# A change to a kernel

A Trainium2 kernel in raw Bass. Each change is traced through the code before it is run; then its result is given, and at the end why.

## The inputs

From the reference program:

~~~python
kernel_name = 'mk_sandwich_d1_jaxref_r4_2db92d'
_drawn_inputs = setup_inputs
def setup_inputs(seed: int=0):
    np.random.seed(seed)
    _w = jnp.asarray
    def _L0_attn_setup():
        import jax, jax.numpy as jnp
        import numpy as np
        DIM = 256
        EPS = 1e-05
        def _layernorm(x, w, b):
            mu = jnp.mean(x, axis=-1, keepdims=True)
            var = jnp.mean(jnp.square(x - mu), axis=-1, keepdims=True)
            return (x - mu) * jax.lax.rsqrt(var + EPS) * w + b
        key = jax.random.key(seed)
        ks = jax.random.split(key, 7)
        C = DIM
        x = jax.random.normal(ks[0], (4, 1024, C), dtype=jnp.float32)
        norm_w = jnp.ones((C,), dtype=jnp.float32)
        norm_b = jnp.zeros((C,), dtype=jnp.float32)
        s = 1.0 / np.sqrt(C)
        qkv_w = jax.random.uniform(ks[1], (3 * C, C), dtype=jnp.float32, minval=-s, maxval=s)
        qkv_b = jax.random.uniform(ks[2], (3 * C,), dtype=jnp.float32, minval=-s, maxval=s)
        proj_w = jax.random.uniform(ks[3], (C, C), dtype=jnp.float32, minval=-s, maxval=s)
        proj_b = jax.random.uniform(ks[4], (C,), dtype=jnp.float32, minval=-s, maxval=s)
        return {'x': x, 'norm_w': norm_w, 'norm_b': norm_b, 'qkv_w': qkv_w, 'qkv_b': qkv_b, 'proj_w': proj_w, 'proj_b': proj_b}
    _L0_attn_in = _L0_attn_setup()
    def _L0_ffn_setup():
        import jax, jax.numpy as jnp
        import numpy as np
        B, M, D = (4, 512, 256)
        N, P = (64, 32)
        key = jax.random.key(seed)
        k1, k2, k3, k4 = jax.random.split(key, 4)
        x = jax.random.normal(k1, (B, M, D), dtype=jnp.float32)
        phi = jax.random.normal(k2, (D, N, P), dtype=jnp.float32) * (1.0 / np.sqrt(D))
        W = jax.random.normal(k3, (N, D, D), dtype=jnp.float32) * (1.0 / np.sqrt(D))
        b = jax.random.normal(k4, (N, D), dtype=jnp.float32) * 0.01
        return {'x': x, 'phi': phi, 'W': W, 'b': b}
    _L0_ffn_in = _L0_ffn_setup()
    _d = {'L0_attn_x': _L0_attn_in['x'], 'L0_attn_norm_w': _L0_attn_in['norm_w'], 'L0_attn_norm_b': _L0_attn_in['norm_b'], 'L0_attn_qkv_w': _L0_attn_in['qkv_w'], 'L0_attn_qkv_b': _L0_attn_in['qkv_b'], 'L0_attn_proj_w': _L0_attn_in['proj_w'], 'L0_attn_proj_b': _L0_attn_in['proj_b'], 'L0_ffn_phi': _L0_ffn_in['phi'], 'L0_ffn_W': _L0_ffn_in['W'], 'L0_ffn_b': _L0_ffn_in['b']}
    _x0 = _d['L0_attn_x']
    _d['L0_attn_x'] = jax.random.normal(jax.random.fold_in(jax.random.key(seed), 1), (2, 2048, 256), dtype=_x0.dtype)
    del _x0
    return _d
def setup_inputs(seed=0):
    import zlib
    import numpy as np
    out = dict(_drawn_inputs(seed))
    spreads = {'L0_attn_norm_w': (1.0, 0.2), 'L0_attn_norm_b': (0.0, 0.1)}
    factors = {'L0_attn_proj_b': 8.0, 'L0_ffn_b': 8.0}
    for name, (base, spread) in spreads.items():
        noise = np.random.default_rng([zlib.crc32(name.encode()), seed]).standard_normal(out[name].shape)
        drawn = base * np.exp(spread * noise) if base else spread * noise
        out[name] = jnp.asarray(drawn.astype(out[name].dtype))
    for name, factor in factors.items():
        out[name] = (out[name] * factor).astype(out[name].dtype)
    return out
~~~

## The kernel

This version passes the check below. Parts that the changes do not touch are left out, as marked.

~~~python
import math
from contextlib import ExitStack
import concourse.bass as bass
from concourse import mybir
F32 = mybir.dt.float32
F16 = mybir.dt.float16
I32 = mybir.dt.int32
ALU = mybir.AluOpType
ACT = mybir.ActivationFunctionType
AX_X = mybir.AxisListType.X
AX_XY = mybir.AxisListType.XY
P = 128
# ... lines 13 to 32 left out
        self.eng, self.sem, self.base, self.n = eng, sem, 0, 0
    def add(self, ins):
        ins.then_inc(self.sem, 1)
        self.n += 1
        return ins
# ... lines 38 to 48 left out
def build(nc, x, norm_w, norm_b, qkv_w, qkv_b, proj_wT, proj_b, phi, ffn_w, ffn_bT, out):
    B, T, C = x.shape
    N, D, _ = ffn_w.shape
    NP = phi.shape[1] * phi.shape[2]
    Q = phi.shape[2]
    NJ = T // P
    K = C // P
    KS = 3 * K
    NB = NP // 512
    NT = NP // P
    TB = 512 // P
    EP = P // Q
    GJ = 4
    XG = B * NJ // GJ
    NG = NJ // GJ
    assert (B, K, TB) == (2, 2, 4)
# ... lines 65 to 71 left out
    with ExitStack() as ctx:
        def sb(name, shape, dt=F32):
            return ctx.enter_context(nc.sbuf_tensor(name, shape, dt))
        def sem(name):
            return ctx.enter_context(nc.semaphore(name))
        xres = sb("xres", [P, B, NJ, C])
        phs = sb("phs", [P, 2, K, NP], F16)
        xx = sb("xx", [P, 2, NJ, C])
# ... lines 80 to 96 left out
        xx16 = xx[:, :, :, :].bitcast(F16)
        xxT = xx16.rearrange("p w j (h k t) -> p w j h k t", h=2, k=K)
        x3n = r_xn[:, 0:B * NJ * C].bitcast(F16).rearrange("p (b j h c) -> p b j h c", b=B, j=NJ, h=2)
        xy = r_y[:, :].rearrange("p (b j c) -> p b j c", b=B, j=NJ)
        yf = r_y[:, :].rearrange("p (b t c) -> p b t c", b=B, t=NT)
        yl0 = r_y[:, :].bitcast(F16).rearrange("p (b t h c) -> p b t h c", b=B, t=NT, h=2)[:, :, :, 0, :]
        yh0 = r_1[:, 4096:6160].bitcast(F16).rearrange("p (b t c) -> p b t c", b=B, t=NT // 2)
        yhl1 = r_xn[:, 4096:8208].bitcast(F16).rearrange("p (b t c) -> p b t c", b=B, t=NT // 2)
        def yh(b, t):
            return yh0[:, b, t, 0:C + 1] if t < NT // 2 else yhl1[:, b, t - NT // 2, 0:C + 1]
        def yl(b, t):
            return yl0[:, b, t] if t < NT // 2 else yhl1[:, b, t - NT // 2, YC:YC + C]
# ... lines 109 to 136 left out
        slT = a.take(2048).rearrange("p (k n b q) -> p k n b q", k=K, n=TB * EP, b=B)
# ... lines 138 to 140 left out
        E1 = a.take(2048)
        ET1 = a.take(2048)
        E0 = r_xn[:, 0:2048]
        eT1 = r_xn[:, 2048:4096].bitcast(F16).rearrange("p (h t m) -> p h t m", h=2, t=NT)
        xdw = xx[:, 1].rearrange("p j c -> p (j c)")
        dB = xdw[:, 0:2048]
        ET0 = xdw[:, 2048:4096]
        Wz = xdw[:, 2048:4096].rearrange("p (n k e) -> p n k e", n=EP, k=K)
        a = Arena(r_2, 6656)
# ... lines 150 to 155 stand in the diff
        fz = a.take(512).rearrange("p (w c) -> p w c", w=2)
        x1_now = a.take(C, F16)
        sm = Arena(small, 700)
        bcol, qbc = sm.take(KS), sm.take(KS)
        wm, pbm = sm.take(K), sm.take(2)
        khalf, half_mean, xhalf = sm.take(1), sm.take(1), sm.take(K * B)
        def per_token():
            return sm.take(B * NJ).rearrange("p (b j) -> p b j", b=B)
        mvx = sm.take(64).rearrange("p (b j s) -> p b j s", b=B, j=NJ)
# ... lines 165 to 171 left out
        sg = sm.take(3)
        isg = sm.take(3)
        epsc = sm.take(1)
        rho = sm.take(1)
# ... lines 176 to 187 left out
        phw = phs[:, :, :, :].rearrange("p h k (q n m) -> p h k q n m", q=EP, n=NB)
# ... lines 189 to 213 left out
        xd_turned, ident16_ready, x1_turned, x1_copied = (
            sem("xd_turned"), sem("ident16_ready"), sem("x1_turned"), sem("x1_copied"))
# ... lines 216 to 225 left out
        ysum_ready, scale_ready, all_scales = sem("ysum_ready"), sem("scale_ready"), sem("all_scales")
# ... lines 227 to 231 left out
        usum_ready = sem("usum_ready")
        el1_pool, yl_pool, stats_read = sem("el1_pool"), sem("yl_pool"), sem("stats_read")
        last_ready = sem("last_ready")
        l_done, m1_ready, m0_ready = sem("l_done"), sem("m1_ready"), sem("m0_ready")
        l_added = sem("l_added")
        m1_masked, m0_masked, m1_folded, m0_folded = (
            sem("m1_masked"), sem("m0_masked"), sem("m1_folded"), sem("m0_folded"))
        E1_ready, E0_ready = sem("E1_ready"), sem("E0_ready")
        E_ready = (E0_ready, E1_ready)
# ... lines 241 to 247 stand in the diff
        dB_loaded, x1_loaded = sem("dB_loaded"), sem("x1_loaded")
        out_stored = [sem(f"out_stored{i}") for i in range(2)]
        y_lots = [(b, 2 * g + h) for g in range(2) for b in (1, 0) for h in range(2)]
        N_PAR = 5
        X_GROUPS = [(0, 0, 2), (0, 2, 2)] + [(b, j, GJ) for b in range(B) for j in range(0, NJ, GJ) if b + j]
        GROUP_OF = {(b, j + i): g for g, (b, j, n) in enumerate(X_GROUPS) for i in range(n)}
        Y_ORDER = [(0, 0), (0, 1), (0, 2), (0, 3), (1, 0), (1, 1), (1, 2), (1, 3), (0, 4), (0, 5), (1, 4), (1, 5), (0, 6), (0, 7), (1, 6), (1, 7)]
        X_ORDER = [(0, 0), (1, 0), (0, 1), (1, 1), (0, 2), (1, 2), (0, 3), (1, 3), (0, 4), (1, 4), (0, 5), (1, 5), (0, 6), (1, 6), (0, 7), (1, 7)]
        Y_AT = {q: i for i, q in enumerate(Y_ORDER)}
# ... lines 257 to 265 left out
        FOLD = [bk[w][:, 288:288 + EP * GJ] for w in range(2)]
# ... lines 267 to 271 left out
        def _(sp):
            def load_x(g):
                b, j, n = X_GROUPS[g]
                sp.dma_start(xres[:, b, j:j + n, :], x_v[:, b, j:j + n, :]).then_inc(x_loaded[g], 16)
            for g in range(NG + 1):
                load_x(g)
            sp.dma_start(w_raw, qkv_w.rearrange("(s p) c -> p s c", p=P)).then_inc(par_loaded, 16)
            sp.dma_start(wbc, norm_w.rearrange("(o c) -> o c", o=1).broadcast_to([P, C])).then_inc(par_loaded, 16)
            sp.dma_start(bbc, norm_b.rearrange("(o c) -> o c", o=1).broadcast_to([P, C])).then_inc(par_loaded, 16)
            sp.dma_start(qbc, qkv_b).then_inc(par_loaded, 16)
            sp.dma_start(wpT, proj_wT.rearrange("(k p) e -> p k e", p=P)).then_inc(par_loaded, 16)
            for g in range(NG + 1, XG + 1):
                load_x(g)
            sp.dma_start(phf, phi_v).then_inc(phi_loaded, 16)
            for w in range(2):
                sp.dma_start(Wt[:, w], w_v[w]).then_inc(W_loaded[w], 16)
            def store_d(nb, j):
                sp.wait_ge(d_copied, nb * NJ + (j + 3))
                for g in range(GJ):
                    sp.dma_start(d_dram[j, :, g, bass.ds(nb * P, P)].rearrange("(q r) m -> r q m", q=EP),
# ... lines 292 to 295 left out
            sp.wait_ge(b_stored, 16)
            for w in range(2):
                sp.dma_start(by[:, w], b_v[w]).then_inc(b_loaded[w], 16)
            sp.wait_ge(xhalf_done, 1)
            sp.dma_start(Wx, w_v[NT - 2]).then_inc(W2_loaded, 16)
            for w in range(2):
                sp.dma_start(byx[:, w], b_v[NT - 2 + w]).then_inc(b23_loaded, 16)
            def load_d(j):
                sp.dma_start(dB, d_dram[bass.ds(j, 1)].rearrange("j p g m -> p (j g m)")).then_inc(dB_loaded, 16)
            def block_io(nb, last):
                for j in range(NJ):
                    store_d(nb, j)
                    if last and j == 9:
                        sp.wait_ge(d_done, nb * NJ + NJ // 2)
                        sp.wait_ge(d_stored[0], nb * (32 * NJ) + 80)
                        load_d(0)
                    q = j // 4
                    if j % 4 == 2:
                        sp.wait_ge(yp_done, (nb - 1) * TB + (q + 1))
                        sp.dma_start(Wt[:, q % 2], w_v[bass.ds((nb - 1) * TB + (q + 2), 1)].rearrange(
                            "t p n k e -> p (t n) k e")).then_inc(W_loaded[q % 2], 16)
                    if j % 4 == 3:
                        sp.wait_ge(y_out, (nb - 1) * TB + (q + 3))
                        sp.dma_start(by[:, q % 2], b_v[bass.ds((nb - 1) * TB + (q + 2), 1)].rearrange(
                            "t p e -> p (t e)")).then_inc(b_loaded[q % 2], 16)
            with sp.Fori(1, NB - 1) as nb:
                block_io(nb, False)
            block_io(NB - 1, True)
            sp.wait_ge(d_done, NB * NJ)
            sp.dma_start(Wz, w_v[NT - 1]).then_inc(W3_loaded, 16)
            def store(b, j, fin):
                wait_apart(sp, fin_ready, fin + 2)
                w = 1 - b
                sp.dma_start(out_v[:, b, bass.ds(j, 1), :].rearrange("p j c -> p (j c)"),
                             fo[:, w, :]).then_inc(out_stored[w], 16)
            for i in range(2):
                sp.wait_ge(d_stored[i], 64 * (NB * NJ // 2) + 16)
# ... lines 333 to 343 stand in the diff
                store(0, j - 3, 2 * j - 4)
                store(1, j - 2, 2 * j - 3)
            store(0, NJ - 3, 2 * NJ - 4)
            store(1, NJ - 2, 2 * NJ - 3)
            store(0, NJ - 2, 2 * NJ - 2)
            for b in (1, 0):
                sp.wait_ge(last_ready, 2 - b)
                sp.dma_start(out_v[:, b, NJ - 1, :], last_fo[:, 1 - b, :]).then_inc(out_stored[1 - b], 16)
            for i in range(2):
                sp.wait_ge(out_stored[i], 16 * (NJ + 1))
        @block.gpsimd
        def _(pool):
# ... lines 356 to 453 left out
            nc.gpsimd.memset(yh0[:, :, :, C:C + 1], 1.0).then_inc(zcol_ready, 1)
            pool.wait_ge(slots_used, NB * NJ + 2)
# ... lines 456 to 460 left out
            def mean(b, seq):
                t = tl[:, 1 - b, :]
                wait_apart(pool, u_copied, seq + 1)
                nc.gpsimd.tensor_scalar(t[:, 2:3], t[:, 0:1], -1.0 / C, 0.0, ALU.mult, ALU.add).then_inc(mean_ready, 1)
            def finish(b, j, seq, n):
                w = 1 - b
                t = tl[:, w, :]
                wait_apart(pool, usq_ready, seq + 3)
# ... lines 469 to 474 left out
                own.add(nc.gpsimd.tensor_tensor(t[:, 7:8], ny[:, bass.ds(j + b * NJ, 1)], t[:, 6:7], ALU.add))
# ... lines 476 to 479 left out
                nc.gpsimd.tensor_tensor(fo[:, w, :], fz[:, w, :],
                                        xres[:, b, bass.ds(j, 1), :].rearrange("p j c -> p (j c)"),
# ... lines 482 to 485 left out
                pool.wait_ge(var_ready, w + 1)
                own.add(nc.gpsimd.tensor_tensor(te[:, w, 1:2], te[:, w, 0:1], mvC[:, w, 1:2], ALU.add))
                own.wait()
                rsqrt(te[:, w, 2:3], te[:, w, 1:2]).then_inc(rstd_ready, 1)
            for h in range(2):
                pool.wait_ge(eh_ready[1], 1 + h)
                t8 = slice(8 * h, 8 * h + 8)
                nc.gpsimd.tensor_tensor(eT1[:, 1, t8, :].rearrange("p t m -> p (t m)"), ET1[:, 1024 * h:1024 * h + 1024],
# ... lines 494 to 505 stand in the diff
            mean(1, 0)
            lo_second(1)
            finish(1, 0, 0, 0)
            mean(0, 1)
            finish(0, 0, 1, 0)
            def comb_pool(j):
                mean(1, 2 * j)
                finish(1, j, 2 * j, j)
                mean(0, 2 * j + 1)
                lo_second(j + 1)
            with pool.Fori(1, NJ - 2) as j:
# ... lines 517 to 525 left out
        def _(act):
# ... lines 527 to 529 left out
            act.sem_inc(ysum_ready, 2)
            def copy(o, i, scale=1.0):
                return nc.scalar.activation(o, i, ACT.Copy, scale=scale)
            def bias_rows():
                act.wait_ge(brow_done, 1)
                copy(b_rows, bk[1][0:N, 0:C]).then_inc(brow_ready, 1)
                act.wait_ge(brow_ready, 1)
                act.dma_start(b_dram, b_rows.unsqueeze(1).broadcast_to([N, Q, C])).then_inc(b_stored, 16)
            def xhat(t):
# ... lines 539 to 542 left out
                nc.scalar.activation(xbuf[:, t % 4, 0:C - 1], xres[:, b, j, 0:C - 1], ACT.Identity,
                                     bias=n1[:, b, j:j + 1], scale=r1[:, b, j:j + 1]).then_inc(xh_ready, 1)
            def xT_copy(p):
                b, j = 2 * p // NJ, 2 * p % NJ
                act.wait_ge(xh_used, 2 * p + 2)
                copy(xx[:, 1 - b, j:j + 2], bk[2 + p % 2][:, :].rearrange("p (j c) -> p j c", j=2)).then_inc(xT_evac, 1)
            def weights_copy():
                act.wait_ge(wprod_done, 1)
                copy(G, bk[0][:, :].rearrange("p (k c) -> p k c", k=K)).then_inc(wprod_evac, 1)
                act.wait_ge(wprod_done, 2)
                copy(U, bk[1][:, :].rearrange("p (k c) -> p k c", k=K)).then_inc(wprod_evac, 1)
            def S_copy(b):
                act.wait_ge(xh_used, NJ * (b + 1))
                copy(S_sb[:, b, 1, P:], psL[:, (2 * b + 1) * 512:(2 * b + 1) * 512 + P]).then_inc(S_evac, 1)
                copy(S_sb[:, b, 0, :], psL[:, 2 * b * 512:2 * b * 512 + C]).then_inc(S_evac, 1)
            def T_copy(b):
                o = (2 * b + 1) * 512 + C
                act.wait_ge(T_done, b + 1)
                copy(S_sb[:, b, 1, 0:P], psL[:, o:o + P]).then_inc(T_evac, 1)
            def R_copy(b):
                act.wait_ge(R_done, b + 1)
                copy(R[:, b], psL[:, 2 * b * 512:(2 * b + 1) * 512].rearrange("p (k c) -> p k c", k=K)).then_inc(R_evac, 1)
            def A_copy(b):
                act.wait_ge(A_done, b + 1)
                copy(A_sb[:, b], psL[:, (2 * b + 1) * 512:(2 * b + 2) * 512].rearrange("p (k c) -> p k c", k=K),
                     scale=1.0 / math.sqrt(C)).then_inc(A_evac, 1)
# ... lines 569 to 579 left out
            def x3_float(b, p):
                act.wait_ge(r3_ready, X_AT[b, p] + 1)
                for t in (2 * p, 2 * p + 1):
                    ins = nc.scalar.activation(xy[:, b, t, :], xres[:, b, t, :], ACT.Identity,
                                               bias=n3[:, b, t:t + 1], scale=r3[:, b, t:t + 1])
                ins.then_inc(x3_ready, 1)
            def x3_hi(b, p):
                t2 = slice(2 * p, 2 * p + 2)
                act.wait_ge(x3_ready, X_AT[b, p] + 1)
                copy(x3n[:, b, t2, 0, :], xy[:, b, t2, :]).then_inc(x3h_ready, 1)
            def xd_hi(p):
                act.wait_ge(xd_turned, p + 1)
                copy(xxT[:, 1, 2 * p:2 * p + 2, 0].rearrange("p j k t -> p j (k t)"),
                     bk[3][:, :].rearrange("p (j c) -> p j c", j=2)).then_inc(xdh_ready, 1)
            def x1_copy(p):
                act.wait_ge(x1_turned, p + 1)
                copy(xx16[:, 0, 2 * p:2 * p + 2].rearrange("p j c -> p (j c)"), X1_BANK[p]).then_inc(x1_copied, 1)
            def tanh(nb, j):
                act.wait_ge(d_done, nb * NJ + (j + 1))
                act.wait_ge(s_split, nb * NJ + (j + 1))
                nc.scalar.activation(tF[:, j % 2, :], bk[j % 2][:, :], ACT.Tanh, scale=khalf).then_inc(t_ready, 1)
            def d_copy(nb, j):
                act.wait_ge(d_stored[j % 2], nb * (32 * NJ) + (64 * (j // 2) + 16))
                copy(dS[:, j % 2, :], bk[j % 2][:, :]).then_inc(d_copied, 1)
            def token_sums_copy():
                act.wait_ge(xs_done, 1)
                for b in range(B):
                    copy(xsum[:, b], bk[2 + b][:, :]).then_inc(xs_copied, 1)
            def half_sums_copy():
                act.wait_ge(xhalf_done, 1)
                copy(xhalf, bk[2][:, 0:K * B]).then_inc(xhalf_ready, 1)
            act.wait_ge(ones_ready, 1)
            copy(tl[:, 0, 0:1], xbuf[:, 0, C - 1:C])
# ... lines 613 to 646 left out
            def y_sum(i, p, out, done):
                act.wait_ge(y_out, i + 3)
                nc.scalar.activation(out, yf[:, :, bass.ds(i, 1), :].rearrange("p b t c -> p b (t c)"), ACT.Abs,
                                     accum_out=ymx[:, bass.ds(i, 1)]).then_inc(done, 1)
            def y_hi(i):
                b, h = y_lots[i]
                g = i // 4
                if g == 0:
                    act.wait_ge(scale_ready, 1)
                    out, scale = yh0[:, b, 4 * h:4 * h + 4, 0:C], sg[:, 1:2]
                else:
                    act.wait_ge(scale_ready, 2)
                    out, scale = yhl1[:, b, 4 * h - 8:4 * h - 4, 0:C], sg[:, 2:3]
                nc.scalar.activation(out, yf[:, b, 4 * h:4 * h + 4, :], ACT.Identity, scale=scale).then_inc(yh_ready, 1)
            def block_act(nb, last):
                for j in range(NJ):
                    tanh(nb, j)
                    d_copy(nb, j)
                    if j % 4 == 2:
                        q = j // 4
                        act.wait_ge(ysum_ready, (nb - 1) * TB + (q + 1))
                        y_sum((nb - 1) * TB + q, q, yabs[:, q % 2].rearrange("p (b c) -> p b c", b=B), ysum_ready)
                    if last and j - 2 in X1_AT:
                        x1_copy(X1_AT[j - 2])
                    if last and j in (5, 7, 9, 11):
                        y_hi((j - 5) // 2)
            with act.Fori(1, NB - 1) as nb:
                block_act(nb, False)
            block_act(NB - 1, True)
            def slots_out_act(i):
                act.wait_ge(slots_used, NB * NJ + 2)
                k, b = i // 2, i % 2
# ... lines 679 to 687 stand in the diff
                c = slice(512 * g, 512 * g + 512)
                src = logits_at(j) if b else E0
                w = 1 - b
                if b:
                    act.wait_ge(l_added, 4 * j + g + 1)
                nc.scalar.activation(E[b][:, c], src[:, c], ACT.Exp, bias=ebias[:, w, g:g + 1],
                                     scale=kap[:, 0:1]).then_inc(E_ready[b], 1)
            def exps(b, j, first):
                if b and not first:
                    act.wait_ge(ET_ready[1], 2 * j)
                act.wait_ge(m1_ready if b else m0_ready, j + 1)
                for g in range(GJ):
                    expo(b, j, g)
            def his(b, j):
                if b:
                    act.wait_ge(comb_done, 2 * j - 1)
                else:
                    act.wait_ge(comb_done, 2 * j)
                hi(b, j, 0)
                hi(b, j, 1)
            def eps_square(b, z, done):
                nc.scalar.activation(tl[:, 1 - b, 1:2], z, ACT.Square, scale=epsc).then_inc(done, 1)
            def u_copy(b, seq):
                w = 1 - b
                act.wait_ge(comb_done, seq + 1)
                act.wait_ge(fin_ready, seq + 1)
                nc.scalar.activation(u[:, w, :], bk[3 - b][:, 0:C], ACT.Copy, accum_out=tl[:, w, 0:1])
                eps_square(b, bk[3 - b][:, C:C + 1], u_copied)
            def u_square(b, seq):
                w = 1 - b
                act.wait_ge(mean_ready, seq + 1)
                act.wait_ge(usq_ready, seq + 1)
                nc.scalar.activation(ujunk[:, w, :], u[:, w, :], ACT.Square, bias=tl[:, w, 2:3],
                                     accum_out=tl[:, w, 3:4]).then_inc(usq_ready, 1)
            def comb_act(j):
                exps(1, j, False)
                u_copy(1, 2 * j - 2)
                exps(0, j, False)
                his(1, j)
                u_square(1, 2 * j - 2)
                u_copy(0, 2 * j - 1)
                his(0, j)
                u_square(0, 2 * j - 1)
            def first_u_copy(b):
                act.wait_ge(comb_done, 2 - b)
                act.wait_ge(all_scales, 1)
                copy(u[:, 1 - b, :], bk[3 - b][:, 0:C], scale=rho).then_inc(uA_copied, 1)
            def first_u_sum(b):
                w = 1 - b
# ... lines 737 to 742 stand in the diff
            slots_out_act(1)
            slots_out_act(3)
            exps(1, 0, True)
            y_sum3(0)
            y_sum3(1)
            y_sum3(2)
            act.wait_ge(m0_ready, 1)
            expo(0, 0, 0)
            expo(0, 0, 1)
            y_sum3(3)
            hi(1, 0, 0)
            hi(1, 0, 1)
            expo(0, 0, 2)
# ... lines 756 to 773 stand in the diff
                comb_act(j)
            for b in (1, 0):
                act.wait_ge(stats_read, 2 - b)
                nc.scalar.activation(te[:, 1 - b, 0:1], bk[3 - b][:, C:C + 1], ACT.Square, scale=epsc).then_inc(eps_ready, 1)
        @block.vector
        def _(dve):
            own = Count(dve, dve_own)
            V = nc.vector
            dve.sem_inc(s_split, 2)
# ... lines 783 to 840 left out
            def pow2_scale(i, top, least, done):
# ... lines 842 to 848 left out
                V.reciprocal(sg[:, c], isg[:, c]).then_inc(done, 1)
# ... lines 850 to 863 left out
            for k in range(K):
                for src, c in phi_quadrants(k):
                    own.add(V.tensor_scalar(phs[:, 0, k, c].rearrange("p (t c) -> p t c", c=Q), src, sg[:, 0:1], None, ALU.mult))
            own.wait()
            for k in range(K):
                for src, c in phi_quadrants(k):
                    ins = V.scalar_tensor_tensor(phs[:, 1, k, c].rearrange("p (t c) -> p t c", c=Q), src, sg[:, 0:1],
# ... lines 871 to 930 left out
            def block_dve(nb, last):
                for j in range(1, NJ):
                    split(nb, j)
                    if j % 4 == 2:
                        y_bias((nb - 1) * TB + j // 4, j // 4, bk[2 + j // 4 % 2], by[:, j // 4 % 2],
                               b_loaded[j // 4 % 2], (nb - 1) * (8 * TB) + (16 * (j // 8) + 16))
# ... lines 937 to 940 left out
                    if last and j in (6, 8, 10, 12):
                        y_lo((j - 6) // 2)
# ... lines 943 to 945 left out
            def top_of(g):
                dve.wait_ge(ysum_ready, 8 * g + 10)
# ... lines 948 to 959 left out
            def slots_out(nb, halves, first=False):
                dve.wait_ge(slots_used, nb * NJ + (NJ + 2))
                if first:
# ... lines 963 to 969 left out
            def y_bias(i, q, bank, rows, loaded, value):
                dve.wait_ge(yp_done, i + 1)
                wait_apart(dve, loaded, value)
                V.tensor_tensor(yf[:, :, bass.ds(i, 1), :].rearrange("p b t c -> p b (t c)"),
                                bank.rearrange("p (b c) -> p b c", b=B),
                                rows.unsqueeze(1).broadcast_to([P, B, C]), ALU.add).then_inc(y_out, 1)
            def y_bias3(q):
                if q < 2:
                    y_bias((NB - 1) * TB + q, q, psL_[q], by[:, q], b_loaded[q], (NB - 1) * (8 * TB) + 16)
                else:
                    y_bias((NB - 1) * TB + q, q, psL_[q], byx[:, q - 2], b23_loaded, 32)
            def y_lo(i):
                b, h = y_lots[i]
                t4 = slice(4 * h, 4 * h + 4)
                dve.wait_ge(yh_ready, i + 1)
                if i < 4:
                    V.scalar_tensor_tensor(yl0[:, b, t4], yf[:, b, t4, :], sg[:, 1:2], yh0[:, b, t4, 0:C],
                                           ALU.mult, ALU.subtract).then_inc(yl_ready, 1)
                else:
                    u4 = slice(4 * h - 8, 4 * h - 4)
                    V.scalar_tensor_tensor(yhl1[:, b, u4, YC:YC + C], yf[:, b, t4, :], sg[:, 2:3], yhl1[:, b, u4, 0:C],
                                           ALU.mult, ALU.subtract).then_inc(yl_ready, 1)
            split(1, 0)
            slots_out(0, range(2 * K), True)
            with dve.Fori(1, NB - 1) as nb:
                own.enter(nb - 1, NJ)
                block_dve(nb, False)
                own.leave(NB - 2)
            block_dve(NB - 1, True)
            def lo(b, j, half):
                dve.wait_ge(eh_ready[b], 2 * j + 1 + half)
                V.tensor_tensor(eT[b][:, 1, 8 * half:8 * half + 8, :].rearrange("p t m -> p (t m)"),
                                ET[b][:, 1024 * half:1024 * half + 1024],
                                eT[b][:, 0, 8 * half:8 * half + 8, :].rearrange("p t m -> p (t m)"),
                                ALU.subtract).then_inc(el_ready[b], 1)
            def turn(b, j, half):
                dve.wait_ge(E_ready[b], 4 * j + 2 * half + 2)
                g2 = slice(2 * half, 2 * half + 2)
                V.transpose(ET[b].rearrange("p (t g r) -> p g t r", g=GJ, r=Q)[:, g2],
                            E[b].rearrange("p (g t c) -> p g t c", g=GJ, c=Q)[:, g2]).then_inc(ET_ready[b], 1)
            def turns(b, j, first=False):
                dve.wait_ge(eh_ready[b], 2 * j)
                if b:
                    if not first:
# ... lines 1014 to 1024 left out
            def mask1():
                own.wait()
                mask(0, m1_masked)
            def mask0(j):
                dve.wait_ge(l_added, 4 * j + 4)
                mask(1, m0_masked)
# ... lines 1031 to 1034 left out
            def exp_bias(w, j, bank, folded, done):
                dve.wait_ge(folded, j + 1)
                own.add(V.tensor_reduce(m1[:, w], bank.rearrange("p (q g) -> p g q", q=EP), AX_X, ALU.max))
                own.wait()
                V.tensor_scalar(ebias[:, w], m1[:, w], kap[:, 1:2], E_LOG, ALU.mult, ALU.add).then_inc(done, 1)
            def comb_dve(j, first):
                if not first:
                    for g in range(GJ):
                        l_max(j, g)
# ... lines 1044 to 1052 stand in the diff
                if first:
                    first_tail(1)
                else:
                    lo(0, j - 1, 0)
                turns(1, j, first)
                turn(1, j, 0)
                exp_bias(1, j, FOLD[1 if first else 0], m0_folded, m0_ready)
# ... lines 1060 to 1067 stand in the diff
            def all_scale():
                dve.wait_ge(scale_ready, 2)
                own.add(V.tensor_tensor(rho, isg[:, 1:2], sg[:, 2:3], ALU.mult))
                V.tensor_scalar(epsc, sg[:, 2:3], math.sqrt(EPS), 2.0 ** 37, ALU.mult, ALU.min).then_inc(all_scales, 1)
            def first_tail(b):
                w = 1 - b
                dve.wait_ge(uA_copied, 2 - b)
                own.add(V.tensor_copy(tl[:, w, 5:6], bk[3 - b][:, C:C + 1]))
# ... lines 1076 to 1083 stand in the diff
            slots_out(NB - 1, (0, 2))
            l_max(0, 3)
            mask1()
            dve.wait_ge(dB_loaded, 16)
            for g in range(GJ):
                add_max(0, g)
            mask0(0)
            exp_bias(0, 0, psL_[3][:, 0:EP * GJ], m1_folded, m1_ready)
            y_bias3(0)
            y_bias3(1)
            for i in range(2):
                dve.wait_ge(d_stored[i], 64 * (NB * NJ // 2) + 16)
            dve.wait_ge(ysum_ready, 2 + (NB - 1) * TB)
            turn(1, 0, 0)
            y_bias3(2)
            exp_bias(1, 0, FOLD[0], m0_folded, m0_ready)
            y_bias3(3)
            turn(1, 0, 1)
            top_of(1)
# ... lines 1103 to 1111 stand in the diff
            l_max(1, 2)
            l_max(1, 3)
            mask1()
            lo(0, 0, 0)
            comb_dve(1, True)
            with dve.Fori(2, NJ) as j:
                own.enter(j - 2, 6)
                comb_dve(j, False)
                own.leave(NJ - 2)
            lo(0, NJ - 1, 0)
# ... lines 1122 to 1130 left out
            def last_tail(b):
                w = 1 - b
                dve.wait_ge(comb_done, 2 * NJ - b)
# ... lines 1134 to 1136 left out
            dve.wait_ge(ET_ready[1], 2 * NJ)
# ... lines 1138 to 1144 left out
        def _(pe):
# ... lines 1146 to 1221 left out
                ins.then_inc(y_done, 1)
            for t in range(B * NJ):
                s_tile(t)
                if t == 7:
                    bias_rows()
                if t == NJ + 1:
                    weight_products()
                    T_step(0)
                if t == NJ + 3:
# ... lines 1231 to 1239 stand in the diff
                pe.wait_ge(xd_ready, p + 1)
                if p == 0:
                    pe.wait_ge(y_added, 16)
                else:
                    pe.wait_ge(xdl_ready, p)
                for t in range(2):
                    for k in range(K):
                        o = t * C + k * P
                        ins = nc.tensor.transpose(bk[3][:, o:o + P], xd[:, 2 * (p % 2) + t, k * P:(k + 1) * P], ident[:, :])
# ... lines 1249 to 1252 left out
            def d_tile(nb, j):
                pe.wait_ge(d_copied, nb * NJ + (j + 1))
                for k in range(K):
                    for hx, hp in ((0, 0), (0, 1), (1, 0)):
                        ins = mm(bk[j % 2][:, :].rearrange("p (q m) -> p q m", q=EP), xxT[:, 1, j, hx, k, :],
                                 phw[:, hp, k, :, bass.ds(nb, 1), :].rearrange("p q n m -> p q (n m)"),
# ... lines 1259 to 1271 left out
            def y_product(yb_, q, last):
                if last and q:
                    pe.wait_ge(x1_copied, (0, 2, 4, 7)[q])
                if last and q == 1:
                    pe.wait_ge(scale_ready, 1)
                pe.wait_ge(W_loaded[q % 2], yb_ * (8 * TB) + (16 * (q // 2) + 16))
                if q == 0:
                    pe.wait_ge(slots_evac, yb_ * 4 + 8)
                pe.wait_ge(y_out, yb_ * TB + (q + 1))
                for b in range(B):
                    for k in range(K):
                        for n in range(EP):
                            ins = mm(bk[2 + q % 2][n * Q:(n + 1) * Q, b * C:(b + 1) * C], slT[:, k, n * TB + q, b, :],
# ... lines 1285 to 1324 left out
            def turn_x1(p, q):
                pe.wait_ge(ident16_ready, 1)
                pe.wait_ge(y_out, (NB - 2) * TB + q + 2)
                if X1_AFTER[p]:
                    pe.wait_ge(x1_copied, X1_AFTER[p])
# ... lines 1330 to 1340 left out
            def fold(w, j, dst, masked, folded):
                pe.wait_ge(masked, j + 1)
                mm(dst, w_fold[:, :], fmax[:, w].rearrange("p q g -> p (q g)"), start=True, stop=True).then_inc(folded, 1)
            def slots_ahead(nb, j, last):
# ... lines 1345 to 1347 left out
                elif not last:
                    d_tile(nb + 1, j + 2 - NJ)
            def block_pe(nb, last):
                for j in range(NJ):
# ... lines 1352 to 1354 left out
                    if last and j == 3:
                        pe.wait_ge(x1_copied, 2)
# ... lines 1357 to 1372 left out
            def first_logits(kb):
                if kb < 2:
                    pe.wait_ge(d_copied, NB * NJ + 1 + kb)
                else:
                    pe.wait_ge(x1_copied, NJ // 2)
                    pe.wait_ge(y_out, 2 + (NB - 1) * TB + kb - TB)
                logits(0, kb, xxT[:, 0, 0])
            with pe.Fori(1, NB - 1) as nb:
                block_pe(nb, False)
            block_pe(NB - 1, True)
            def high(b, t, acc, first):
                mm(acc, eT[b][:, 0, t, :], yh(b, t), start=first, stop=False)
# ... lines 1385 to 1387 left out
            def lows_ready(b, j, half):
                if b:
                    pe.wait_ge(el_ready[1], 2 * j + half - 1)
                else:
                    pe.wait_ge(el_pool if half else el_ready[0], j + 1)
            def first_combine(b):
                acc = (bk[3 - b][:, 0:C + 1], bk[1 - b][:, 0:C + 1])
                pe.wait_ge(E1_ready, 4)
                pe.wait_ge(m0_masked, 1)
# ... lines 1397 to 1405 left out
                else:
                    fold(0, 1, FOLD[0], m1_masked, m1_folded)
# ... lines 1408 to 1411 left out
                            pe.wait_ge(yl_ready, 5 + (t - 8) // 4)
                        else:
                            pe.wait_ge(yl_pool, 1 + (t - 8) // 4)
                    high(b, t, acc[1], t == 8)
                for t in range(8 * b, NT):
                    if t % 8 == 0:
                        if b:
                            pe.wait_ge(el1_pool, 2)
                        else:
# ... lines 1421 to 1438 stand in the diff
                        lows_ready(b, j, t // 8)
                    ins = low(b, t, acc, t == NT - 1)
                ins.then_inc(comb_done, 1)
            def next_logits(j):
                pe.wait_ge(E1_ready, 4 * j)
                pe.wait_ge(m0_masked, j)
                pe.wait_ge(x1_loaded, 16 * j - 16)
                for g in range(GJ):
                    logits(j, g, x1_now.rearrange("p (h k t) -> p h k t", h=2, k=K))
            def y_product3(q):
                if q == 0:
                    pe.wait_ge(slots_evac, NB * 4 + 2)
                    pe.wait_ge(slots_evac_act, 2)
                if q == TB - 1:
                    pe.wait_ge(m1_ready, 1)
                if q < 2:
                    W, loaded, value = Wt[:, q], W_loaded[q], (NB - 1) * (8 * TB) + 16
# ... lines 1456 to 1458 left out
                t = (NB - 1) * TB + q
                for b in range(B):
                    for k in range(K):
                        for n in range(EP):
                            ins = mm(psL_[q][n * Q:(n + 1) * Q, b * C:(b + 1) * C], slT[:, k, n * TB + q, b, :],
# ... lines 1464 to 1467 left out
            fold(0, 0, psL_[3][:, 0:EP * GJ], m1_masked, m1_folded)
            y_product3(1)
            y_product3(2)
            pe.wait_ge(E1_ready, 1)
            fold(1, 0, FOLD[0], m0_masked, m0_folded)
            y_product3(3)
            for kb in range(4):
                pe.wait_ge(y_out, 2 + (NB - 1) * TB + kb + 1)
                logits(1, kb, xxT[:, 0, 1])
                if kb == 1:
                    pe.wait_ge(E1_ready, 2)
                    top_fold(1, bk[1][:, 304:304 + EP])
# ... lines 1480 to 1486 stand in the diff
            combine(1, NJ - 1, 2 * NJ - 2, False)
            combine(0, NJ - 1, 2 * NJ - 1, False)
def kernel(**inputs):
    import numpy as np
    import concourse.bacc as bacc
    from concourse.bass_utils import run_bass_kernel_spmd
    nc = bacc.Bacc("TRN2", target_bir_lowering=False, num_devices=1)
    laid = {
# ... lines 1495 to 1514 left out
~~~

## The check

Each version is built for the chip and then run in the instruction-level simulator with its race detector on. The run must end, and the outputs must be finite and agree with the reference within bounds. A version can fail by a data race, a semaphore race, a deadlock, NaN or inf, wrong values, a read of memory that it has not written, or a refusal by the build. The simulator fills memory that was never written with NaN and refuses most reads of bytes that still belong to an earlier tile.

## Change 1, to the kernel above

~~~diff
--- before.py
+++ after.py
@@ -150,6 +150,7 @@
         eT0 = a.take(2048, F16).rearrange("p (h t m) -> p h t m", h=2, t=NT)
         E, ET, eT = (E0, E1), (ET0, ET1), (eT0, eT1)
         yabs3 = a.take(2048).rearrange("p (w n) -> p w n", w=4)
+        ys = yabs3.rearrange("p w n -> p (w n)").rearrange("p (i t c) -> p i t c", i=2, c=C)
         u = a.take(512).rearrange("p (w c) -> p w c", w=2)
         fo = a.take(512).rearrange("p (w c) -> p w c", w=2)
         ujunk = a.take(512).rearrange("p (w c) -> p w c", w=2)
@@ -241,7 +242,8 @@
         ET_ready = [sem(f"ET_ready{b}") for b in range(B)]
         eh_ready, el_ready = [sem(f"eh_ready{b}") for b in range(B)], [sem(f"el_ready{b}") for b in range(B)]
         el_pool = sem("el_pool")
-        comb_done, yA_scaled = sem("comb_done"), sem("yA_scaled")
+        comb_done, ys_ready = sem("comb_done"), sem("ys_ready")
+        yA_scaled = [sem(f"yA_scaled{b}") for b in range(B)]
         uA_copied, uB_added, u_copied, mean_ready, usq_ready = (
             sem("uA_copied"), sem("uB_added"), sem("u_copied"), sem("mean_ready"), sem("usq_ready"))
         eps_ready, var_ready, fin_ready = sem("eps_ready"), sem("var_ready"), sem("fin_ready")
@@ -333,11 +335,16 @@
             sp.wait_ge(y_out, 2 + (NB - 1) * TB + 2)
             sp.wait_ge(m0_masked, 1)
             load_d(1)
+            def load_x1(j):
+                sp.dma_start(x1_now, xx16[:, 0, bass.ds(j, 1)].rearrange("p j c -> p (j c)")).then_inc(x1_loaded, 16)
             def loads(j):
                 wait_apart(sp, m0_masked, j)
-                sp.dma_start(x1_now, xx16[:, 0, bass.ds(j, 1)].rearrange("p j c -> p (j c)")).then_inc(x1_loaded, 16)
+                load_x1(j)
                 load_d(j)
-            loads(2)
+            sp.wait_ge(x1_copied, NJ // 2)
+            load_x1(2)
+            sp.wait_ge(m0_masked, 2)
+            load_d(2)
             store(1, 0, 1)
             with sp.Fori(3, NJ) as j:
                 loads(j)
@@ -494,12 +501,12 @@
                                         eT1[:, 0, t8, :].rearrange("p t m -> p (t m)"), ALU.subtract).then_inc(el1_pool, 1)
             pool.wait_ge(scale_ready, 2)
             pool.wait_ge(ysum_ready, 2 + NB * TB)
-            ys = yabs3.rearrange("p w n -> p (w n)").rearrange("p (i t c) -> p i t c", i=2, c=C)
-            for i in range(2):
-                own.add(nc.gpsimd.tensor_scalar(ys[:, i], yf[:, 0, 8 + 4 * i:12 + 4 * i, :], sg[:, 2:3], 0.0, ALU.mult, ALU.add))
+            own.add(nc.gpsimd.tensor_scalar(ys[:, 0], yf[:, 0, 8:12, :], sg[:, 2:3], 0.0, ALU.mult, ALU.add))
             own.wait()
             for i in range(2):
                 pool.wait_ge(yh_ready, 7 + i)
+                if i:
+                    pool.wait_ge(ys_ready, 1)
                 nc.gpsimd.tensor_tensor(yhl1[:, 0, 4 * i:4 * i + 4, YC:YC + C], ys[:, i], yhl1[:, 0, 4 * i:4 * i + 4, 0:C],
                                         ALU.subtract).then_inc(yl_pool, 1)
             lo_second(0)
@@ -679,9 +686,9 @@
                 nc.scalar.activation(slT[:, k, :, b, :], psL[:, i * 512:(i + 1) * 512].rearrange("p (n q) -> p n q", q=Q),
                                      ACT.Identity, bias=xhalf[:, i:i + 1],
                                      scale=(0.5 - b) / (X_SCALE * S_SCALE)).then_inc(slots_evac_act, 1)
-            def hi(b, j, half):
-                if half == 0:
-                    act.wait_ge(ET_ready[b], 2 * j + 2)
+            def hi(b, j, half, alone=False):
+                if alone or half == 0:
+                    act.wait_ge(ET_ready[b], 2 * j + (half + 1 if alone else 2))
                 copy(eT[b][:, 0, 8 * half:8 * half + 8, :].rearrange("p t m -> p (t m)"),
                      ET[b][:, 1024 * half:1024 * half + 1024]).then_inc(eh_ready[b], 1)
             def expo(b, j, g):
@@ -737,6 +744,8 @@
                 act.wait_ge(uB_added, 2 - b)
                 nc.scalar.activation(ujunk[:, w, :], u[:, w, :], ACT.Copy, accum_out=tl[:, w, 0:1]).then_inc(usum_ready, 1)
                 eps_square(b, tl[:, w, 4:5], u_copied)
+            def scale_yl(b):
+                copy(yl0[:, b, 0:8], yl0[:, b, 0:8], scale=rho).then_inc(yA_scaled[b], 1)
             def y_sum3(q):
                 act.wait_ge(yp_done, (NB - 1) * TB + 2)
                 y_sum((NB - 1) * TB + q, q, yabs3[:, q].rearrange("p (b c) -> p b c", b=B), ysum_ready)
@@ -756,18 +765,29 @@
             expo(0, 0, 3)
             y_hi(4)
             y_hi(5)
-            hi(0, 0, 0)
-            hi(0, 0, 1)
+            hi(0, 0, 0, True)
             y_hi(6)
             y_hi(7)
+            hi(0, 0, 1, True)
+            act.wait_ge(ysum_ready, 2 + NB * TB)
+            copy(ys[:, 1], yf[:, 0, 12:16, :], scale=sg[:, 2:3]).then_inc(ys_ready, 1)
             exps(1, 1, False)
             first_u_copy(1)
-            exps(0, 1, False)
+            scale_yl(1)
+            act.wait_ge(m0_ready, 2)
+            act.wait_ge(comb_done, 1)
+            expo(0, 1, 0)
+            expo(0, 1, 1)
+            hi(1, 1, 0, True)
+            expo(0, 1, 2)
+            expo(0, 1, 3)
+            hi(1, 1, 1, True)
             first_u_sum(1)
-            his(1, 1)
-            u_square(1, 0)
             first_u_copy(0)
             his(0, 1)
+            scale_yl(0)
+            copy(yh0[:, 0, :, 0:C], yh0[:, 0, :, 0:C], scale=rho).then_inc(yA_scaled[0], 1)
+            u_square(1, 0)
             first_u_sum(0)
             u_square(0, 1)
             with act.Fori(2, NJ) as j:
@@ -1044,9 +1064,12 @@
                     mask1()
                 dve.wait_ge(ET_ready[0], 2 * j)
                 wait_apart(dve, dB_loaded, 16 * j + 16)
+                if first:
+                    exp_bias(0, j, FOLD[0], m1_folded, m1_ready)
                 add_max(j, 0)
                 add_max(j, 1)
-                exp_bias(0, j, FOLD[0 if first else 1], m1_folded, m1_ready)
+                if not first:
+                    exp_bias(0, j, FOLD[1], m1_folded, m1_ready)
                 add_max(j, 2)
                 add_max(j, 3)
                 mask0(j)
@@ -1060,8 +1083,12 @@
                 turn(1, j, 1)
                 turns(0, j)
                 turn(0, j, 0)
-                turn(0, j, 1)
-                lo(1, j, 0)
+                if first:
+                    lo(1, j, 0)
+                    turn(0, j, 1)
+                else:
+                    turn(0, j, 1)
+                    lo(1, j, 0)
                 lo(1, j, 1)
                 if first:
                     first_tail(0)
@@ -1076,8 +1103,8 @@
                 own.wait()
                 own.add(V.tensor_tensor(tl[:, w, 4:5], bk[1 - b][:, C:C + 1], tl[:, w, 5:6], ALU.add))
                 V.tensor_tensor(u[:, w, :], bk[1 - b][:, 0:C], u[:, w, :], ALU.add).then_inc(uB_added, 1)
-                own.add(V.tensor_scalar(yh0[:, b, :, 0:C], yh0[:, b, :, 0:C], rho, None, ALU.mult))
-                V.tensor_scalar(yl0[:, b, 0:8], yl0[:, b, 0:8], rho, None, ALU.mult).then_inc(yA_scaled, 1)
+                if b:
+                    V.tensor_scalar(yh0[:, b, :, 0:C], yh0[:, b, :, 0:C], rho, None, ALU.mult).then_inc(yA_scaled[b], 1)
             l_max(0, 0)
             l_max(0, 1)
             l_max(0, 2)
@@ -1103,9 +1130,9 @@
             dve.wait_ge(yp_done, NB * TB)
             turn(0, 0, 0)
             top_scale(1, bk[1][:, 304:304 + EP])
-            turn(0, 0, 1)
             y_lo(4)
             y_lo(5)
+            turn(0, 0, 1)
             all_scale()
             l_max(1, 0)
             l_max(1, 1)
@@ -1231,9 +1258,9 @@
                     R_step(0)
                 if t == NJ + 5:
                     A_step(0)
-                if t == NJ + 2:
+                if t == NJ + 6:
                     phi_turn()
-                if t == NJ + 4:
+                if t == NJ + 8:
                     phi_broadcast()
             pe.wait_ge(phi_scale, 1)
             def turn_xd(p):
@@ -1421,18 +1448,24 @@
                             pe.wait_ge(el_pool if t else el_ready[0], 1)
                     ins = low(b, t, acc[t // 8], t % 8 == 7)
                 ins.then_inc(comb_done, 1)
-            def combine(b, j, seq, more):
+            def combine(b, j, seq, more, second=False):
                 acc = bk[3 - b][:, 0:C + 1]
-                pe.wait_ge(u_copied, seq - 1)
-                pe.wait_ge(yA_scaled, 2 - b)
+                if second:
+                    pe.wait_ge(uA_copied, 2 - b)
+                    pe.wait_ge(uB_added, 2 - b)
+                else:
+                    pe.wait_ge(u_copied, seq - 1)
+                pe.wait_ge(yA_scaled[b], 2)
                 pe.wait_ge(eh_ready[b], 2 * j + 1)
                 for t in range(NT):
                     if t == 8:
-                        if more and not b:
+                        if second and not b:
+                            fold(0, j + 1, FOLD[1], m1_masked, m1_folded)
+                        elif more and not b:
                             fold(1, j + 1, FOLD[0], m0_masked, m0_folded)
                         pe.wait_ge(eh_ready[b], 2 * j + 2)
                     high(b, t, acc, t == 0)
-                if b and more:
+                if b and more and not second:
                     fold(0, j + 1, FOLD[1], m1_masked, m1_folded)
                 for t in range(NT):
                     if t % 8 == 0:
@@ -1480,7 +1513,11 @@
             first_combine(1)
             first_combine(0)
             fold(1, 1, FOLD[1], m0_masked, m0_folded)
-            with pe.Fori(1, NJ - 1) as j:
+            next_logits(2)
+            combine(1, 1, 2, True, True)
+            combine(0, 1, 3, True, True)
+            fold(1, 2, FOLD[0], m0_masked, m0_folded)
+            with pe.Fori(2, NJ - 1) as j:
                 next_logits(j + 1)
                 combine(1, j, 2 * j, True)
                 combine(0, j, 2 * j + 1, True)
~~~

### Trace

1. The diff, hunk by hunk.
 - `ys` becomes a view of `yabs3` at the top.
 - `yA_scaled` becomes two semaphores, and `ys_ready` is new.
 - SP: the trip-2 `x1_now` load waits on `x1_copied` instead of `m0_masked`; the `dB` load keeps `m0_masked` 2.
 - Pool: it scales only `ys[:, 0]`, and waits `ys_ready` before the second subtract.
 - ACT: `hi` gains `alone`, with a per-half `ET_ready` count; `scale_yl` is added; the tail is reordered.
 - DVE: `exp_bias(0, 1)` moves before `add_max`; `lo`, `turn` and `y_lo` are reordered; `first_tail` gives up the `yl0` scaling and the `yh0` scaling for b=0.
 - PE: `phi_turn` and `phi_broadcast` move later; the first looped combine is peeled with `second`; `FOLD` banks swap for that trip.

2. `ys` shape and owner. `yabs3` has 4 × 512 = 2048 words, and each `ys[:, i]` has 4 × 256 = 1024. `ys[:, 1]` is therefore `yabs3` w = 2 and 3, the scratch outputs of `y_sum3(2)` and `y_sum3(3)`. With NB = 4 and TB = 4, `act.wait_ge(ysum_ready, 2 + NB * TB)` is 18, met only after all 16 sums. The copy overwrites finished scratch. `sg[:, 2:3]` is settled, because `y_hi(4)` already waited `scale_ready` 2. Pool reads `ys[:, 1]` after `ys_ready` 1. This hand-over is sound.

3. `yA_scaled` counts. For b=1, `scale_yl(1)` adds 1 and DVE `first_tail(1)` adds 1, giving 2. For b=0, ACT's `scale_yl(0)` and its `yh0` copy give 2. PE waits `yA_scaled[b]` for 2, the total in each case. `scale_yl(1)` follows `first_u_copy(1)`, which waits `comb_done` 1, so PE has finished reading `yl0[:, 1]`. `scale_yl(0)` follows `comb_done` 2. No early rewrite shows here.

4. Is `x1_now` free at the early trip-2 load? `x1_copied` reaching NJ // 2 = 8 shows that the source is ready. The earlier printed logits use `xxT[:, 0, 0]` and `xxT[:, 0, 1]`, and the first printed read of `x1_now` is `next_logits(2)`, behind `x1_loaded` 16. The load meets no printed earlier user under the name `x1_now`.

5. The new `hi` waits. What does one `ET_ready` increment cover? The writer is
 `V.transpose(ET[b].rearrange("p (t g r) -> p g t r", g=GJ, r=Q)[:, g2], ...)` with `g2 = slice(2 * half, 2 * half + 2)`.
 Column t·128 + g·32 + r holds tile t and group g. `turn(b, j, 0)` writes groups 0 and 1 for all 16 t: columns 0–63 of every 128-column stretch from 0 to 2047. `turn(b, j, 1)` writes columns 64–127 of every stretch. The turn halves split by group, not by t.

6. The reader is `copy(eT[b][:, 0, 8 * half:8 * half + 8, :]..., ET[b][:, 1024 * half:1024 * half + 1024])`. Half 0 reads columns 0–1023, which are t = 0..7 with all four groups. It needs both turns. The old wait on half 0 was `2 * j + 2`, which covers both. With `alone=True` and half 0 the wait becomes 2j + 0 + 1. For `hi(0, 0, 0, True)` that is `ET_ready[0] >= 1`, met by `turn(0, 0, 0)` alone.

7. Could another wait still place `turn(0, 0, 1)` before that read? DVE now runs `turn(0, 0, 0)`, `top_scale(1, ...)`, `y_lo(4)`, `y_lo(5)`, `turn(0, 0, 1)`. `y_lo(4)` waits `yh_ready` 5 and `y_lo(5)` waits `yh_ready` 6, which are ACT's `y_hi(4)` and `y_hi(5)`. ACT runs `expo(0, 0, 3)`, `y_hi(4)`, `y_hi(5)`, `hi(0, 0, 0, True)`. When `y_hi(5)` completes, ACT has only the already met count 1 before its read, while DVE still has `y_lo(5)` ahead of its second turn. Nothing orders the turn first.

8. Could the read be ordered first instead? `turn(0, 0, 1)` waits `E_ready[0]` for 4, given by `expo(0, 0, 3)`, which stands before `hi` on ACT. `yh_ready` 6 also precedes `hi`. No printed wait of DVE names `eh_ready[0]` 1 before `turn(0, 0, 1)`. ACT reading `ET0` columns 64–127, 192–255 and so on up to 1023 is therefore unordered with DVE writing those same columns. The engines are independent processors, as the Trainium skill's architecture overview says, and only a semaphore orders them.

9. What would that read return? `ET0` is `xdw[:, 2048:4096]`, and those bytes hold earlier `xx` data. Groups 2 and 3 of the high part of `eT0` would be formed from them. `hi(0, 0, 1, True)` waits `ET_ready[0]` 2 and is complete, but it writes t = 8..15 only, so it repairs nothing. Wrong values in that high part would follow, behind the race.

10. The same form appears at j=1: `hi(1, 1, 0, True)` waits `ET_ready[1] >= 3`. Counts 1 and 2 came from j=0, and count 3 is `turn(1, 1, 0)`. `turn(1, 1, 1)` needs `E_ready[1]` 8, which `exps(1, 1, False)` already gave. Its groups 2 and 3 are again read without an ordering. `m0_ready` 2 comes from `exp_bias(1, 1, ...)`, whose place before `turn(1, 1, 1)` gives no cover.

11. Is there a cycle from the moved `exp_bias(0, 1, FOLD[0], m1_folded, m1_ready)`? It waits `m1_folded` 2, given by `fold(0, 1, FOLD[0], ...)` in `first_combine`, which needs `m1_masked` 2, raised by an earlier `mask1()`. The waits printed before the fold are `E1_ready` 4 and `m0_masked` 1, both from j=0. No printed wait there needs `add_max(1, ...)`. Some lines around the fold are left out.

12. Peeled PE trip. `combine(1, 1, 2, True, True)` waits `uA_copied` 1, `uB_added` 1 and `yA_scaled[1]` 2. `combine(0, 1, 3, True, True)` waits for 2, 2 and 2. The m1 fold for j=2 now sits in the b=0 combine, and `fold(1, 2, FOLD[0], ...)` follows. ACT's `u_square(1, 0)` after `scale_yl(0)` needs `mean_ready` 1 from Pool, which depends on `u_copied` 1 from `first_u_sum(1)`, earlier on ACT. No cycle appears.

13. Weighing. The count hand-overs in steps 2 to 4 hold. The `alone` wait mistakes a group half for a t half. The unordered pair is ACT's `hi(0, 0, 0, True)` read of `ET0` against DVE's `turn(0, 0, 1)` write, present on every schedule because no wait covers it in either direction. It is met before the j=1 instance and before any output comparison. The forecast is a data race.

Verdict before the run: it fails with a data race (chance of passing: 4 in 100).

### Result

The version failed with a data race.

~~~text
RaceCondition: Single-core race (core 0)
WRITE(xx) without proper synchronization with prior op READ(xx) which is Activation instruction #327, but this WRITE is only synchronized with Activation instructions through #326.
Prior Instruction I-2163 : ACT Activation wait:S[ET_ready0]>=1 out=[dt.float16@r_2_set:[[13312, 128], [1, 1024]]] in=[dt.float32@xx_set+6144:[[8192, 128], [1, 1024]], 0, 1, 0] func=ActivationFunctionType.Copy  update:S[eh_ready0]++1
Current Instruction I-3193 : DVE StreamTranspose wait:S[E0_ready]>=4 out=[dt.float32@xx_set+6208:[[8192, 128], [32, 2], [128, 16], [1, 32]]] in=[dt.float32@r_xn_set+1024:[[8208, 128], [1, 1024]]]  update:S[ET_ready0]++1
~~~

## Trying a fix

Steps 5 to 8 found this: instruction #327 is `hi(0, 0, 0, True)`, reading from 6144 after `ET_ready0` 1; I-3193 is `turn(0, 0, 1)`, writing from 6208. Every `alone` call needs both turns, count `2 * j + 2`; one line also cures step 10's `hi(1, 1, 0, True)`.

~~~diff
--- before.py
+++ after.py
@@ -689,5 +689,5 @@
             def hi(b, j, half, alone=False):
                 if alone or half == 0:
-                    act.wait_ge(ET_ready[b], 2 * j + (half + 1 if alone else 2))
+                    act.wait_ge(ET_ready[b], 2 * j + 2)
                 copy(eT[b][:, 0, 8 * half:8 * half + 8, :].rearrange("p t m -> p (t m)"),
                      ET[b][:, 1024 * half:1024 * half + 1024]).then_inc(eh_ready[b], 1)
~~~

Each `hi` now reads after both group halves are written. No cycle appears: `y_hi(4)`, `y_hi(5)` and `expo(0, 0, 3)` precede the first wait, and at j=1 `turn(1, 1, 1)` needs only `E1_ready` 8, given by `exps(1, 1, False)`. The later reordering and the peeled combines have not been exercised yet. A hidden second fault is the main risk. Chance of passing: 80 in 100.

The patched version passed the check.

The run confirms that count `2 * j + 2` orders both turns before each `alone` copy; it does not show whether step 10's pair alone would have failed, and the patched version was not run on a chip. This cures the fault. It gives up `hi(0, 0, 0, True)` running before `turn(0, 0, 1)`, and `hi(1, 1, 0, True)` before `turn(1, 1, 1)`, and keeps the rest of the change. The second half's own wait is now redundant, since half 0 has already waited for the same count on ACT.

## Why change 1 failed

The rule is that an access by one engine is ordered against another's only by semaphores, as the Trainium skill's architecture overview says. Before the change, half 0 waited for `2 * j + 2` and half 1 followed it on ACT, so both turns preceded either copy. By the code, a chip can meet the fault too: after `y_hi(5)` ACT can read while DVE still has `y_lo(5)` before the turn, so groups 2 and 3 can be stale (not run).

The trace in hindsight. Steps 5 to 8 decided it: turn halves split by group, `hi` halves by t. Their counts and columns hold.

Step 1 has a false sentence. It says "`FOLD` banks swap for that trip". The peeled trip still uses `FOLD[1]` for `fold(0, 2, ...)` and `FOLD[0]` for `fold(1, 2, ...)`; only their places moved, the first from `combine(1, ...)` into `combine(0, ...)` and the second from inside `combine(0, ...)` to after it.

Step 10's second fault was real in the code but not reached by the failing run; in the patched version `hi(1, 1, 0, True)` waits for 4. Step 11 rested partly on left-out lines around the fold.

To carry over. When a wait is lowered from both halves to one, write out the columns that each half of the producer writes and each half of the consumer reads; a shared word "half" may name different axes, as group and tile do here.
